# A change to a kernel

A Trainium2 kernel in raw Bass. Each change is traced through the code before it is run; then its result is given, and at the end why.

## The inputs

From the reference program:

~~~python
kernel_name = 'mk_xattn_ffn_d4_seqx_r8_e6ba6d'
~~~

The reference program's inputs, by name, type and shape:

~~~text
x: float32 [4, 256, 128]
ctx_1024: float32 [4, 512, 128]
mask_BxS2_bk0: bool [4, 512]
mask_1x1xSxS2_bk0: bool [1, 1, 256, 512]
mask_BxS2_bf1: bool [4, 512]
L0_xattn_g1: float32 [128]
L0_xattn_b1: float32 [128]
L0_xattn_g2: float32 [128]
L0_xattn_b2: float32 [128]
L0_xattn_Wq: float32 [128, 1024]
L0_xattn_Wkv: float32 [128, 2048]
L0_xattn_Wout: float32 [1024, 128]
L0_ffn_Wg: float32 [128, 8]
L0_ffn_Ws1: float32 [128, 256]
L0_ffn_Ws3: float32 [128, 256]
L0_ffn_Ws2: float32 [256, 128]
L0_ffn_We1: float32 [8, 128, 256]
L0_ffn_We3: float32 [8, 128, 256]
L0_ffn_We2: float32 [8, 256, 128]
L1_xattn_Wq: float32 [128, 128]
L1_xattn_Wk: float32 [128, 128]
L1_xattn_Wv: float32 [128, 128]
L1_xattn_Wo: float32 [128, 128]
L1_xattn_bo: float32 [128]
L1_ffn_routing_W: float32 [8, 128]
L1_ffn_expert_bias: float32 [8]
L1_ffn_sW1: float32 [128, 64]
L1_ffn_sb1: float32 [64]
L1_ffn_sW2: float32 [64, 128]
L1_ffn_sb2: float32 [128]
L1_ffn_rW1: float32 [8, 128, 64]
L1_ffn_rb1: float32 [8, 64]
L1_ffn_rW2: float32 [8, 64, 128]
L1_ffn_rb2: float32 [8, 128]
L2_xattn_Wq: float32 [128, 128]
L2_ffn_W1: float32 [8, 128, 512]
L2_ffn_b1: float32 [8, 512]
L2_ffn_W2: float32 [8, 512, 128]
L2_ffn_b2: float32 [8, 128]
L2_ffn_gate_W: float32 [128, 8]
L2_ffn_shared_W: float32 [128, 128]
L2_ffn_shared_b: float32 [128]
L2_ffn_gamma: float32 [128]
L2_ffn_beta: float32 [128]
L3_xattn_Wq: float32 [128, 128]
L3_xattn_bq: float32 [128]
L3_xattn_Wk: float32 [128, 128]
L3_xattn_bk: float32 [128]
L3_xattn_Wv: float32 [128, 128]
L3_xattn_bv: float32 [128]
L3_xattn_Wo: float32 [128, 128]
L3_xattn_bo: float32 [128]
L3_ffn_gate_w: float32 [128, 4]
L3_ffn_gate_b: float32 [4]
L3_ffn_sw1: float32 [2, 128, 512]
L3_ffn_sb1: float32 [2, 512]
L3_ffn_sw2: float32 [2, 512, 128]
L3_ffn_sb2: float32 [2, 128]
L3_ffn_rw1: float32 [4, 128, 512]
L3_ffn_rb1: float32 [4, 512]
L3_ffn_rw2: float32 [4, 512, 128]
L3_ffn_rb2: float32 [4, 128]
~~~

## The kernel

This version passes the check below. Parts that the changes do not touch are left out, as marked.

~~~python
from contextlib import ExitStack
import concourse.bass as bass
from concourse import mybir
ALU = mybir.AluOpType
ACT = mybir.ActivationFunctionType
F32 = mybir.dt.float32
U8 = mybir.dt.uint8
AX_X = mybir.AxisListType.X
P = 128
D = 128
EPS = 1e-5
FAR = 1e30
NEVER = 3.0e38
HEADS = 16
MOE = {
# ... lines 16 to 20 left out
PHASES = ["a0", "f0", "a1", "f1", "a2", "f2", "a3", "f3"]
RUNS = [(t, r) for t in PHASES for r in range(2)]
def build(nc, a, out):
    B, S, _ = a["x"].shape
    S2 = a["ctx_1024"].shape[1]
    NT, CT = S // P, S2 // P
    KV0 = S2 + S
    HALF = HEADS // 2
    ATT = {
# ... lines 30 to 33 left out
    with ExitStack() as ctx:
        def sb(name, shape, dt=F32):
            return ctx.enter_context(nc.sbuf_tensor(name, shape, dt))
# ... lines 37 to 43 left out
        w_dn = {"f1": sb("dn_f1", [P, 10, D])}
        big = sb("big", [P, 2 * 8 * 512])
        w_up["f0"] = big[:, 0:9 * 512].rearrange("p (e j f) -> p e j f", e=9, j=2)
        w_dn["f0"] = big[:, 9 * 512:9 * 768].rearrange("p (e c o) -> p e c o", e=9, c=2)
        w_up["f2"] = w_up["f3"] = big_up = big[:, 0:4096].rearrange("p (e f) -> p e f", e=8)
        w_dn["f2"] = w_dn["f3"] = big_dn = big[:, 4096:8192].rearrange("p (e c o) -> p e c o", e=8, c=4)
        w_shared2 = sb("w_shared2", [P, D])
        w_gate = {t: sb("gate_" + t, [P, MOE[t]["routed"]]) for t in MOE}
        b_gate = {"f1": sb("bgate_f1", [P, 8]), "f3": sb("bgate_f3", [P, 4])}
        b_up = {"f1": sb("bup_f1", [P, 5]), "f2": sb("bup_f2", [P, 32]), "f3": sb("bup_f3", [P, 24])}
        b_dn = {"f1": sb("bdn_f1", [9, D]), "f2": sb("bdn_f2", [8, D]), "f3": sb("bdn_f3", [6, D])}
# ... lines 55 to 57 left out
        bo = {"a1": sb("bo_a1", [P, D]), "a3": sb("bo_a3", [P, D])}
        sb2 = sb("sb2", [P, 3, D])
        ident = sb("ident", [P, P])
        rowmask = sb("rowmask", [P, 2 + HEADS])
        neg_half = sb("neg_half", [P, 6])
        pos_half = sb("pos_half", [P, 2, 8])
        bias1 = sb("bias1", [P, NT, S2])
        bias2 = sb("bias2", [P, NT, S])
        mask1_u8 = sb("mask1_u8", [P, NT, S2], U8)
        tok = sb("tok", [P, 2, CT + NT, D])
        X = tok[:, :, CT:CT + NT, :]
        nrm = sb("nrm", [P, CT + NT, D])
# ... lines 70 to 75 left out
        xnT = sb("xnT", [P, 2, S])
        mask_u8 = sb("mask_u8", [P, 2, 2, S2], U8)
        bias0 = sb("bias0", [P, KV0])
        bias3 = bias0[:, 0:S2]
        keysT = sb("keysT", [P, HALF, KV0])
        vals = sb("vals", [P, 6, 1024])
# ... lines 82 to 88 stand in the diff
        linv_wide = sb("linv_wide", [P, 2, NT, P])
        o_raw = sb("o_raw", [P, 2, S])
        oT = sb("oT", [P, HALF, S])
        hT = keysT[:, 0:4, 0:512].rearrange("p a (b c) -> p a b c", b=2)
        act_tmp = prob[:, :, 0:S]
        logit = sb("logit", [P, NT, 8])
        top8 = sb("top8", [P, NT, 8])
        cut = sb("cut", [P, NT, 8])
        rt = [sb(f"rt{i}", [P, NT, 8]) for i in range(5)]
        rsum = sb("rsum", [P, NT])
# ... lines 99 to 105 stand in the diff
        end_rstd = sb("end_rstd", [P, NT])
        ps = ctx.enter_context(nc.psum_tensor("ps", [P, 8, 512], F32))
        def sem(name):
            return ctx.enter_context(nc.semaphore(name))
# ... lines 110 to 115 left out
        names = ["stats", "rstd", "normed", "xT", "xnT", "x_done", "loaded", "vals_zeroed", "big0_loaded", "big2_loaded", "big3_loaded", "dve_step", "pool_step", "stored", "ended"]
        for t in PHASES:
            if t[0] == "a":
                names += [t + "_" + n for n in ("proj", "ev_dve", "ev_act", "qproj", "qm", "scores", "biased", "exped",
                                                "turned", "pt_dve", "y")]
                if t != "a2":
                    names += [t + "_" + n for n in ("pt_act", "av", "o_raw", "linv", "r", "oT",
                                                    "qm_act" if t == "a0" else "q_sb")]
# ... lines 124 to 134 stand in the diff
            once = {"stats": NT, "rstd": 1, "normed": NT, "xT": NT, "xnT": 1, "x_done": NT}[name]
            more = {"stats": CT + NT, "rstd": 1, "normed": CT + NT, "xT": CT, "xnT": 1}.get(name, 0)
            return once * nth(t, r) + more * min(nth(t, r), 2)
        def since(t, r, name):
            if r == 0:
                return 0
            if t == "a2":
                return {"proj": 1 + NT, "scores": NT, "biased": NT, "exped": NT, "turned": NT, "pt_dve": NT,
                        "y": NT}.get(name, 1)
            if t[0] == "a":
                nj, nch, units = len(proj_jobs(t)), HEADS // ATT[t]["hpc"], HEADS * NT
# ... lines 146 to 152 stand in the diff
                    "r_act": 3 if t == "f1" else 1}.get(name, 1)
        def proj_jobs(t, r=0):
            if t == "a0":
                keys = [(hi - lo, wkv0[:, P * c:P * c + P], kvT[:, lo:hi])
# ... lines 157 to 159 left out
            return [(S2, wqkv[t][:, 1, :], ctxT[:, r, :])] + \
                [(D, ctxT[:, r, P * k:P * k + P], wqkv[t][:, 2, :]) for k in range(CT)]
        def proj_out(t, j):
            if t == "a0":
# ... lines 164 to 166 left out
                k, half = (j - 2 * HALF) // 2, j % 2
                return vals[:, k, 512 * half:512 * half + 512], ps[:, j % 6, :]
            if j == 0:
                return keysT[:, 0, 0:S2], ps[:, 0, :]
            return vals_pad[:, j - 1, :, 0:8], ps[:, j % 6, 0:D].rearrange("p (h i) -> p h i", i=8)
# ... lines 172 to 188 left out
        def _(sp):
# ... lines 190 to 192 left out
            def rest(dst, src):
# ... lines 194 to 206 left out
            for t, l in (("a1", "L1"), ("a3", "L3")):
                wo = a[f"{l}_xattn_WoT"].rearrange("(c j i) o -> j i c o", c=4, j=4)
# ... lines 209 to 246 left out
            with sp.Fori(0, B // 2) as i:
# ... lines 248 to 265 left out
                sp.wait_ge(s["x_done"], before("f0", 1, "x_done") + NT)
# ... lines 267 to 269 left out
                sp.wait_ge(s["x_done"], before("f2", 1, "x_done") + NT)
# ... lines 271 to 274 left out
                for r in range(2):
                    sp.wait_ge(s["x_done"], before("f3", r, "x_done") + NT)
# ... lines 277 to 284 left out
        def _(pool):
            nc.gpsimd.memset(wo_pad["a1"][:], 0.0).then_inc(zeroed, 1)
            nc.gpsimd.memset(wo_pad["a3"][:], 0.0).then_inc(zeroed, 1)
# ... lines 288 to 291 left out
            nc.gpsimd.memset(bias0[:], 0.0).then_inc(zeroed, 1)
            nc.gpsimd.memset(neg_half[:], -0.5).then_inc(zeroed, 1)
            nc.gpsimd.memset(pos_half[:], 0.5).then_inc(zeroed, 1)
            nc.gpsimd.memset(ident[:], 0.0).then_inc(zeroed, 1)
# ... lines 296 to 300 left out
            for t in range(NT):
                nc.gpsimd.affine_select(out=bias2[:, t, :], in_=bias2[:, t, :], compare_op=ALU.is_ge, fill=-FAR,
                                        base=P * t, pattern=[[-1, S]], channel_multiplier=1).then_inc(consts_ready, 1)
# ... lines 304 to 312 left out
            with pool.Fori(0, B // 2):
                def root(mean_var, tmp, dst, signal):
                    nc.gpsimd.tensor_scalar(tmp, mean_var[:, :, 1], EPS, None, ALU.add).then_inc(s["pool_step"], 1)
# ... lines 316 to 319 left out
                def ready_next(t, r):
# ... lines 321 to 327 left out
                    if t == "f1":
                        pool.wait_ge(s["f1_r_mid"], since(t, r, "r_mid") + 1)
                        nc.gpsimd.tensor_tensor(rt[3][:], rt[2][:], pos_half[:], ALU.pow).then_inc(s["f1_r_pool"], 1)
                ready_next(*RUNS[0])
                for n, (t, r) in enumerate(RUNS):
                    if (t, r) == ("f0", 0):
                        pool.wait_ge(s["x_done"], before(t, r, "x_done"))
                        nc.gpsimd.memset(vals_pad, 0.0).then_inc(s["vals_zeroed"], 1)
                    if n + 1 < len(RUNS):
                        ready_next(*RUNS[n + 1])
                    if t == "f2":
                        pool.wait_ge(s["f2_e_stats"], since(t, r, "e_stats") * NT + NT)
                        root(end_mv[:], end_var[:], end_rstd[:], s["f2_e_rstd"])
                iteration_end(pool, "pool")
        @block.tensor
        def _(pe):
            mm, tr = nc.tensor.matmul, nc.tensor.transpose
# ... lines 345 to 347 left out
            for c in range(4):
                m = mm(ps[:, 0, 0:D], vals[:, c, 0:P], wo_pad["a3"][:, c, :],
# ... lines 350 to 352 left out
            def turn_x(t, r):
                ready, seen = before(t, r, "normed"), before(t, r, "xnT")
                if t == "a0":
                    for k in range(CT):
                        pe.wait_ge(s["normed"], ready + k + 1)
                        tr(ps[:, 7, P * k:P * k + P], nrm[:, k, :], ident[:]).then_inc(s["xT"], 1)
                    ready += CT + NT
                    pe.wait_ge(s["xnT"], seen + 1)
                for k in range(NT):
                    pe.wait_ge(s["normed"], ready + k + 1)
                    tr(ps[:, 7, P * k:P * k + P], nrm[:, CT + k, :], ident[:]).then_inc(s["xT"], 1)
            def route(t, r):
                if t[0] == "a":
                    return
                pe.wait_ge(s["xnT"], before(t, r, "xnT") + 1)
# ... lines 368 to 373 stand in the diff
                    if j >= 6:
                        k = j - 6
                        pe.wait_ge(s[t + ("_ev_act" if k % 2 else "_ev_dve")],
# ... lines 377 to 382 stand in the diff
                    lhsT = wq0[:, P * c:P * c + P] if t == "a0" else wqkv[t][:, 0, :]
                    rhs = kvT[:, S2:KV0] if t == "a0" else xnT[:, r, :]
                    mm(ps[:, 6 + c % 2, 0:S], lhsT, rhs, start=True, stop=True).then_inc(s[t + "_qproj"], 1)
            def attention(t, r, after):
                nk, hpc, rows = ATT[t]["nk"], ATT[t]["hpc"], ATT[t]["rows"]
                half = nk // P // 2
                nj = len(proj_jobs(t))
                pe.wait_ge(s[t + "_ev_dve"], since(t, r, "ev_dve") + (nj + 1) // 2)
# ... lines 391 to 397 stand in the diff
                                   since(t, r, "qm") + 2 * (h // 4) + h % 2 + 1)
                    else:
                        pe.wait_ge(s[t + "_qm"], since(t, r, "qm") + h + 1)
                    if u >= 2:
                        pe.wait_ge(s[t + "_biased"], since(t, r, "biased") + u - 1)
                    lhsT = qm[:, h, P * qt:P * qt + P]
                    m = mm(ps[:, 2 * (u % 2), 0:512], lhsT, kt[:, 0:512], start=True, stop=True)
                    if nk > 512:
                        m = mm(ps[:, 2 * (u % 2) + 1, 0:nk - 512], lhsT, kt[:, 512:nk], start=True, stop=True)
                    m.then_inc(s[t + "_scores"], 1)
                def turn(u):
                    pe.wait_ge(s[t + "_exped"], since(t, r, "exped") + u + 1)
                    for g in range(2):
                        if u >= 1:
                            pe.wait_ge(s[t + ("_pt_act" if g else "_pt_dve")], since(t, r, "pt_dve") + u)
                        for k in range(half):
# ... lines 414 to 445 stand in the diff
                        route(*after)
                nch = HEADS // hpc
                wo = wo0 if t == "a0" else wo_pad[t]
# ... lines 449 to 459 stand in the diff
                        .then_inc(s[t + "_proj"], 1)
                mm(ps[:, 6, 0:S], wq2[:], xnT[:, r, :], start=True, stop=True).then_inc(s[t + "_qproj"], 1)
                turn_x(*after)
                pe.wait_ge(s[t + "_qm"], since(t, r, "qm") + 1)
                pe.wait_ge(s[t + "_ev_dve"], since(t, r, "ev_dve") + 1)
                pe.wait_ge(s[t + "_ev_act"], since(t, r, "ev_act") + 1)
                for qt in range(NT):
                    mm(ps[:, 2 + qt, 0:S], qm[:, 0, P * qt:P * qt + P], keysT[:, 0, 0:S], start=True, stop=True) \
                        .then_inc(s[t + "_scores"], 1)
                for qt in range(NT):
                    pe.wait_ge(s[t + "_exped"], since(t, r, "exped") + qt + 1)
                    for k in range(qt + 1):
                        m = tr(ps[:, 4 + qt, P * k:P * k + P], prob[:, qt, P * k:P * k + P], ident[:])
                    m.then_inc(s[t + "_turned"], 1)
                route(*after)
# ... lines 475 to 481 stand in the diff
                cfg = MOE[t]
# ... lines 483 to 491 stand in the diff
                units = [(g, c) for g in range(len(groups)) for c in range(nch)]
                def up(u):
                    g, c = units[u]
                    if u >= 4:
                        pe.wait_ge(s[t + ("_h" if t == "f0" else "_act")], since(t, r, "up") + u - 3)
                    e = groups[g][0]
                    if t == "f0":
                        for j in range(2):
                            m = mm(ps[:, u % 4, S * j:S * j + S], w_up[t][:, e, j, P * c:P * c + P], xnT[:, r, :],
                                   start=True, stop=True)
                    elif t == "f1":
                        m = mm(ps[:, u % 4, 0:S], w_up[t][:, e:e + 2, :].rearrange("p a b -> p (a b)"), xnT[:, r, :],
                               start=True, stop=True)
                    else:
                        m = mm(ps[:, u % 4, 0:S], w_up[t][:, e, P * c:P * c + P], xnT[:, r, :], start=True, stop=True)
                    m.then_inc(s[t + "_up"], 1)
                def down(g):
# ... lines 509 to 515 stand in the diff
                                u = g * nch + c
                                w = w_dn[t][:, e, :] if t == "f1" else w_dn[t][:, e, c, :]
                                m = mm(ps[:, 4 + n % 2, P * k:P * k + P], hT[:, u % 8 // 2, u % 2, P * k:P * k + P], w,
# ... lines 519 to 526 stand in the diff
                    m.then_inc(s[t + "_combT"], 1)
                    pe.wait_ge(s[t + "_combT_sb"], since(t, r, "combT_sb") + 1)
                    for k in range(NT):
                        m = mm(ps[:, 6, P * k:P * k + P], combT[0:ne, P * k:P * k + P], b_dn[t][:], start=True, stop=True)
                    m.then_inc(s[t + "_b2"], 1)
                for u in range(nch):
                    up(u)
                for g in range(len(groups)):
                    for u in range(nch * (g + 1), min(nch * (g + 2), len(units))):
                        up(u)
                    down(g)
                    if g == 1 and t != "f0":
                        biases()
                    if after and g == 2:
                        turn_x(*after)
                    if after and g == 3:
                        route(*after)
            with pe.Fori(0, B // 2):
# ... lines 545 to 551 stand in the diff
                        pe.wait_ge(w_rest, n_rest[0])
                    if t[0] == "f":
                        mixture(t, r, after)
                        continue
                    pe.wait_ge(s["xnT"], before(t, r, "xnT") + (2 if t == "a0" else 1))
# ... lines 557 to 564 left out
        def _(act):
            f = nc.scalar.activation
            def attention(t, r, after):
                nk, hpc = ATT[t]["nk"], ATT[t]["hpc"]
                half = nk // P // 2
                U = HEADS * NT
# ... lines 571 to 584 stand in the diff
                    if c >= 2:
                        act.wait_ge(s[t + "_oT"], since(t, r, "oT") + c - 1)
                    nc.scalar.copy(o_raw[:, c % 2, :], ps[:, 6, 0:S]).then_inc(s[t + "_o_raw"], 1)
                for i in range(U + 7):
                    if i < U:
# ... lines 590 to 596 left out
                    if i >= 6 and (i - 6) % (NT * hpc) == NT * hpc - 1 and (i - 6) // (NT * hpc) < HEADS // hpc:
                        copy_out((i - 6) // (NT * hpc))
            def ready_tokens(t, r):
                n = before(t, r, "xT")
                if t == "a0":
# ... lines 602 to 605 left out
                    f(kvT[:, S2:KV0], ps[:, 7, 0:S], ACT.Identity, bias=gb0[:, 3:4], scale=gb0[:, 2:3]) \
                        .then_inc(s["xnT"], 1)
                    return
                act.wait_ge(s["xT"], n + NT)
                nc.scalar.copy(xnT[:, r, :], ps[:, 7, 0:S]).then_inc(s["xnT"], 1)
            def ready_router(t, r):
                if t == "f0":
                    act.wait_ge(s[t + "_logit"], since(t, r, "logit") + 1)
                    f(rt[1][:], logit[:], ACT.Exp, scale=-1.0).then_inc(s[t + "_r_act"], 1)
                elif t == "f1":
                    act.wait_ge(s[t + "_logit"], since(t, r, "logit") + 1)
                    f(rt[1][:], logit[:], ACT.Abs).then_inc(s[t + "_r_act"], 1)
                    act.wait_ge(s[t + "_r_act"], since(t, r, "r_act") + 1)
                    f(rt[1][:], rt[1][:], ACT.Exp, scale=-1.0).then_inc(s[t + "_r_act"], 1)
                    act.wait_ge(s[t + "_r_act"], since(t, r, "r_act") + 2)
                    f(rt[1][:], rt[1][:], ACT.Ln, bias=1.0).then_inc(s[t + "_r_act"], 1)
# ... lines 622 to 631 stand in the diff
                        ready_tokens(*after)
                    if after and u == (5 * nch if t == "f0" else 4 * nch + nch // 2):
                        ready_router(*after)
                    e, c = groups[u // nch][0], u % nch
                    act.wait_ge(s[t + "_up"], since(t, r, "up") + u + 1)
                    h = hT[:, u % 8 // 2, u % 2, :]
                    if t == "f0":
                        if u >= 4:
                            act.wait_ge(s[t + "_h"], since(t, r, "h") + u - 3)
                        f(act_tmp[:, u % 4, :], ps[:, u % 4, 0:S], ACT.Silu).then_inc(s[t + "_act"], 1)
# ... lines 642 to 644 left out
                    col = e // 2 if t == "f1" else e * nch + c
                    f(h, ps[:, u % 4, 0:S], {"f1": ACT.Silu, "f2": ACT.Gelu, "f3": ACT.Relu}[t],
                      bias=b_up[t][:, col:col + 1]).then_inc(s[t + "_act"], 1)
            with act.Fori(0, B // 2):
                ready_tokens(*RUNS[0])
                for n, (t, r) in enumerate(RUNS):
                    after = RUNS[n + 1] if n + 1 < len(RUNS) else None
# ... lines 652 to 654 left out
                    if t == "a2":
                        act.wait_ge(s[t + "_proj"], since(t, r, "proj") + 1 + NT)
                        nc.scalar.copy(vals[:, 2, 0:S], ps[:, 1, 0:S]).then_inc(s[t + "_ev_act"], 1)
                    else:
                        nj = len(proj_jobs(t))
                        if t == "a1":
                            act.wait_ge(s["vals_zeroed"], 1)
                        for j in range(1, nj, 2):
                            act.wait_ge(s[t + "_proj"], since(t, r, "proj") + j + 1)
                            dst, src = proj_out(t, j)
                            nc.scalar.copy(dst, src).then_inc(s[t + "_ev_act"], 1)
                    if t == "a0":
# ... lines 667 to 681 left out
                    else:
                        act.wait_ge(s[t + "_qproj"], since(t, r, "qproj") + 1)
                        if t == "a3":
                            f(o_raw[:, 0, :], ps[:, 6, 0:S], ACT.Identity, bias=bqk3[:, 0:1]).then_inc(s[t + "_q_sb"], 1)
                        else:
                            nc.scalar.copy(o_raw[:, 0, :], ps[:, 6, 0:S]).then_inc(s[t + "_q_sb"], 1)
# ... lines 688 to 690 left out
        def _(dve):
# ... lines 692 to 698 left out
            v.tensor_tensor(bo["a3"][:], bo["a3"][:], ps[:, 0, 0:D], ALU.add).then_inc(setup_dve, 1)
            dve.wait_ge(setup_dve, 2)
            step = [0]
            def link(ins):
                step[0] += 1
                ins.then_inc(s["dve_step"], 1)
                dve.wait_ge(s["dve_step"], step[0])
            def spread(src, lo, hi):
                for k in range(lo, hi):
                    ins = v.bn_stats(stats[:, k, :], src[:, k, :])
# ... lines 709 to 711 left out
            def normed(src, lo, hi, n_rstd):
                dve.wait_ge(s["rstd"], n_rstd)
                for k in range(lo, hi):
                    v.tensor_scalar(nrm[:, k, :], src[:, k, :], mv[:, k, 0:1], rstd[:, k:k + 1], ALU.subtract, ALU.mult) \
                        .then_inc(s["normed"], 1)
            def ready_spread(t, r):
                if nth(t, r) >= 2:
                    dve.wait_ge(s["x_done"], NT * (nth(t, r) - 1))
                dve.wait_ge(s["xT"], before(t, r, "xT"))
                if t == "a0":
# ... lines 722 to 724 left out
            def ready_normed(t, r):
                n, m = before(t, r, "rstd"), before(t, r, "normed")
                if t != "a0":
# ... lines 728 to 733 left out
            def ready_context(t, r):
                if t != "a0":
                    return
                dve.wait_ge(s["xT"], before(t, r, "xT") + CT)
                if r == 1:
                    dve.wait_ge(s["a0_qproj"], HALF)
                v.tensor_scalar(kvT[:, 0:S2], ps[:, 7, 0:S2], gb0[:, 0:1], gb0[:, 1:2], ALU.mult, ALU.add) \
                    .then_inc(s["xnT"], 1)
            def attention(t, r, after):
                nk, hpc, rows, scale = (ATT[t][x] for x in ("nk", "hpc", "rows", "scale"))
                half = nk // P // 2
                U = HEADS * NT
                def add_bias(u):
                    dve.wait_ge(s[t + "_scores"], since(t, r, "scores") + u + 1)
                    if u >= 4:
# ... lines 749 to 764 stand in the diff
                    hs = slice(hpc * c, hpc * c + hpc)
                    link(v.reciprocal(linv[:, hs, :], lsum[:, hs, :]))
                    if c >= 2:
                        dve.wait_ge(s[t + "_r"], since(t, r, "r") + c - 1)
                    for qt in range(NT):
                        ins = v.tensor_copy(linv_wide[:, c % 2, qt, :].rearrange("p (h r) -> p h r", h=hpc),
                                            linv[:, hs, qt:qt + 1].broadcast_to([P, hpc, rows]))
                    ins.then_inc(s[t + "_linv"], 1)
                def scale_out(c):
                    dve.wait_ge(s[t + "_r"], since(t, r, "r") + c + 1)
                    dve.wait_ge(s[t + "_o_raw"], since(t, r, "o_raw") + c + 1)
                    v.tensor_tensor(oT[:, c, :], o_raw[:, c % 2, :], ps[:, 6, S:2 * S], ALU.mult).then_inc(s[t + "_oT"], 1)
                w = NT * hpc
                for i in range(U + 8):
# ... lines 779 to 792 left out
                    if i >= 3 and (i - 3) % w == w - 1 and (i - 3) // w < HEADS // hpc:
                        inverse((i - 3) // w)
                    if i >= 7 and (i - 7) % w == w - 1 and (i - 7) // w < HEADS // hpc:
                        scale_out((i - 7) // w)
                if t != "a0":
                    for k in range(NT):
# ... lines 799 to 805 stand in the diff
                ready_spread(*after)
                dve.wait_ge(s[t + "_proj"], since(t, r, "proj") + 1)
                v.tensor_copy(keysT[:, 0, 0:S], ps[:, 0, 0:S]).then_inc(s[t + "_ev_dve"], 1)
                dve.wait_ge(s[t + "_qproj"], since(t, r, "qproj") + 1)
                v.tensor_copy(qm[:, 0, :], ps[:, 6, 0:S]).then_inc(s[t + "_qm"], 1)
                ready_normed(*after)
                for qt in range(NT):
                    dve.wait_ge(s[t + "_scores"], since(t, r, "scores") + qt + 1)
                    v.tensor_tensor_reduce(out=prob[:, qt, 0:S], in0=ps[:, 2 + qt, 0:S], in1=bias2[:, qt, :],
                                           scale=-float(D ** -0.5), scalar=NEVER, op0=ALU.add, op1=ALU.min,
                                           accum_out=negmax[:, qt:qt + 1]).then_inc(s[t + "_biased"], 1)
# ... lines 817 to 823 stand in the diff
                link(v.reciprocal(linv[:, 0, :], lsum[:, 0, :]))
                for qt in range(NT):
                    dve.wait_ge(s[t + "_y"], since(t, r, "y") + qt + 1)
                    v.scalar_tensor_tensor(out=X[:, r, qt, :], in0=ps[:, qt, 0:D], scalar=linv[:, 0, qt:qt + 1],
                                           in1=X[:, r, qt, :], op0=ALU.mult, op1=ALU.add).then_inc(s["x_done"], 1)
                ready_weights(*after)
            def ready_logits(t, r):
                if t[0] == "a":
                    return
                E = MOE[t]["routed"]
                if E < 8:
                    link(v.memset(logit[:], -1e38))
                fixed = 1.0 / 3.0 if t == "f0" else MOE[t]["fixed"]
                v.memset(comb[:, r], fixed)
                dve.wait_ge(s[t + "_logits"], since(t, r, "logits") + 1)
                lg = ps[:, 7, 0:8 * NT].rearrange("p (k e) -> p k e", e=8)[:, :, 0:E]
                if t in b_gate:
                    for k in range(NT):
                        ins = v.tensor_tensor(logit[:, k, 0:E], b_gate[t][:], lg[:, k, :], ALU.add)
# ... lines 843 to 848 stand in the diff
                link(ins)
                if t in ("f2", "f3"):
                    for k in range(NT):
                        ins = v.tensor_scalar(rt[1][:, k, :], logit[:, k, :], top8[:, k, 0:1], None, ALU.subtract)
                    ins.then_inc(s[t + "_r_mid"], 1)
                link(v.memset(top8[:, :, 2:8], NEVER))
                for k in range(NT):
                    ins = v.match_replace(cut[:, k, :], top8[:, k, :], logit[:, k, :], -NEVER)
                link(ins)
                link(v.tensor_tensor(rt[0][:], cut[:], logit[:], ALU.not_equal))
            def ready_weights(t, r):
                if t[0] == "a":
                    return
                E = MOE[t]["routed"]
                if t == "f0":
                    dve.wait_ge(s[t + "_r_act"], since(t, r, "r_act") + 1)
                    link(v.tensor_scalar(rt[2][:], rt[1][:], 1.0, None, ALU.add))
                    link(v.reciprocal(rt[3][:], rt[2][:]))
                elif t == "f1":
                    dve.wait_ge(s[t + "_r_act"], since(t, r, "r_act") + 3)
                    v.scalar_tensor_tensor(out=rt[2][:], in0=logit[:], scalar=0.0, in1=rt[1][:], op0=ALU.max,
                                           op1=ALU.add).then_inc(s[t + "_r_mid"], 1)
                    dve.wait_ge(s["f1_r_pool"], since("f1", r, "r_pool") + 1)
                else:
                    dve.wait_ge(s[t + "_r_act"], since(t, r, "r_act") + 1)
                if t == "f1":
                    v.tensor_tensor(comb[:, r, :, 0:E], rt[3][:, :, 0:E], rt[0][:, :, 0:E], ALU.mult).then_inc(s[t + "_comb"], 1)
                else:
                    link(v.tensor_tensor(rt[4][:], rt[3][:], rt[0][:], ALU.mult))
                    link(v.tensor_reduce(rsum[:], (rt[3] if t == "f3" else rt[4])[:], AX_X, ALU.add))
                    link(v.reciprocal(rinv[:], rsum[:]))
                    for k in range(NT):
                        ins = v.tensor_scalar(comb[:, r, k, 0:E], rt[4][:, k, 0:E], rinv[:, k:k + 1],
                                              1.0 / 3.0 if t == "f0" else 1.0, ALU.mult, ALU.mult)
                    ins.then_inc(s[t + "_comb"], 1)
                dve.wait_ge(s[t + "_comb"], since(t, r, "comb") + 1)
            def mixture(t, r, after):
                groups, nch = expert_groups(t), MOE[t]["chunks"]
# ... lines 887 to 898 stand in the diff
                        dve.wait_ge(s[t + "_down"], since(t, r, "down") + down_before(t, u))
                    v.tensor_tensor(hT[:, u % 8 // 2, u % 2, :], act_tmp[:, u % 4, :], ps[:, u % 4, S:2 * S], ALU.mult) \
                        .then_inc(s[t + "_h"], 1)
                def add_expert(n, e):
                    dve.wait_ge(s[t + "_down"], since(t, r, "down") + n + 1)
                    for k in range(NT):
                        if n >= 1:
                            dve.wait_ge(s[t + "_y_used"], since(t, r, "y_used") + NT * (n - 1) + k + 1)
                        last = t == "f0" and n == ne - 1
                        v.scalar_tensor_tensor(out=total[:, k, :], in0=ps[:, 4 + n % 2, P * k:P * k + P],
                                               scalar=comb[:, r, k, e:e + 1], in1=total[:, k, :], op0=ALU.mult,
                                               op1=ALU.add).then_inc(s["x_done" if last else t + "_y_used"], 1)
                def turned_weights():
                    dve.wait_ge(s[t + "_combT"], since(t, r, "combT") + 1)
                    v.tensor_copy(combT[0:ne, :], ps[0:ne, 6, 0:S]).then_inc(s[t + "_combT_sb"], 1)
                if t == "f0":
                    for u in range(nch):
                        hidden(u)
                for g in range(len(groups)):
                    if t == "f0":
                        for u in range(nch * (g + 1), min(nch * (g + 2), nch * len(groups))):
                            hidden(u)
                    for i, e in enumerate(groups[g]):
# ... lines 922 to 926 left out
                    if g == 1 and t != "f0":
# ... lines 928 to 932 left out
                if t == "f0":
                    return
                dve.wait_ge(s[t + "_b2"], since(t, r, "b2") + 1)
                dve.wait_ge(s[t + "_y_used"], since(t, r, "y_used") + NT * ne)
                for k in range(NT):
                    ins = v.tensor_tensor(total[:, k, :], total[:, k, :], ps[:, 6, P * k:P * k + P], ALU.add)
                    if t == "f2":
                        link(ins)
                    else:
                        ins.then_inc(s["x_done"], 1)
                if t == "f2":
                    for k in range(NT):
                        ins = v.bn_stats(end_stats[:, k, :], acc[:, k, :])
                    link(ins)
                    for k in range(NT):
                        v.bn_aggr(end_mv[:, k, :], end_stats[:, k, :]).then_inc(s["f2_e_stats"], 1)
                    dve.wait_ge(s["f2_e_rstd"], since("f2", r, "e_rstd") + 1)
                    for k in range(NT):
                        ins = v.tensor_scalar(acc[:, k, :], acc[:, k, :], end_mv[:, k, 0:1], end_rstd[:, k:k + 1],
                                              ALU.subtract, ALU.mult)
                    for j, op in ((1, ALU.mult), (2, ALU.add)):
                        link(ins)
                        for k in range(NT):
                            ins = v.tensor_tensor(acc[:, k, :], acc[:, k, :], sb2[:, j, :], op)
                    link(ins)
                    for k in range(NT):
                        v.tensor_tensor(X[:, r, k, :], X[:, r, k, :], acc[:, k, :], ALU.add).then_inc(s["x_done"], 1)
            with dve.Fori(0, B // 2):
# ... lines 961 to 965 left out
                for n, (t, r) in enumerate(RUNS):
                    after = RUNS[n + 1] if n + 1 < len(RUNS) else None
                    dve.wait_ge(s["x_done"], before(t, r, "x_done"))
# ... lines 969 to 979 left out
                        v.tensor_scalar(bias0[:, 0:S2], mask_u8[:, r, 0 if t == "a0" else 1, :], -1.0, FAR, ALU.add, ALU.mult)
                    for j in range(0, len(proj_jobs(t)), 2):
                        dve.wait_ge(s[t + "_proj"], since(t, r, "proj") + j + 1)
                        dst, src = proj_out(t, j)
                        if t == "a3" and j == 0:
                            ins = v.tensor_scalar(dst, src, bqk3[:, 1:2], None, ALU.add)
                        else:
                            ins = v.tensor_copy(dst, src)
                        ins.then_inc(s[t + "_ev_dve"], 1)
                    if t == "a0":
                        for c in range(0, HALF, 2):
                            dve.wait_ge(s[t + "_qproj"], since(t, r, "qproj") + c + 1)
                            for j in range(2):
                                v.tensor_scalar(qm[:, 2 * c + j, :], ps[:, 6, 0:S], rowmask[:, j:j + 1], None, ALU.mult) \
                                    .then_inc(s[t + "_qm"], 1)
                    else:
                        dve.wait_ge(s[t + "_q_sb"], since(t, r, "q_sb") + 1)
                        for h in range(HEADS):
                            v.tensor_scalar(qm[:, h, :], o_raw[:, 0, :], rowmask[:, 2 + h:3 + h], None, ALU.mult) \
                                .then_inc(s[t + "_qm"], 1)
# ... lines 1000 to 1028 left out
~~~

## The check

Each version is built for the chip and then run in the instruction-level simulator with its race detector on. The run must end, and the outputs must be finite and agree with the reference within bounds. A version can fail by a data race, a semaphore race, a deadlock, NaN or inf, wrong values, a read of memory that it has not written, or a refusal by the build. The simulator fills memory that was never written with NaN and refuses most reads of bytes that still belong to an earlier tile. The race detector takes semaphore waits and drains, with what follows from them, as order. Queue order serves between TensorE's matmuls and transposes, except in the row-tile case below; on another engine it does not order a compute instruction's write after an earlier compute instruction's read, whatever the distance. It also counts as data races, when nothing orders them, two engines on one PSUM bank and 32-partition quadrant, reads included; two matmuls from different row tiles of one tiling mode into one bank and quadrant; and two Pool instructions in which different Q7 cores both read or both write the same 16 partitions, the cores being counted from each operand's start partition. A wait on an engine's compute instruction covers its earlier compute instructions. Most reads of SBUF or PSUM bytes last written under another tensor's name are refused, padding included.

## Change 1, to the kernel above

~~~diff
--- before.py
+++ after.py
@@ -82,7 +82,7 @@
         vals_pad = vals[:, 0:2, :].rearrange("p a b -> p (a b)").rearrange("p (k h r) -> p k h r", k=CT, h=HEADS)
         qm = sb("qm", [P, HEADS, S])
         prob = sb("prob", [P, 4, KV0])
-        probT = sb("probT", [P, 2, 6, S])
+        probT = sb("probT", [P, 24, P])
         negmax = sb("negmax", [P, HEADS * NT])
         lsum = sb("lsum", [P, HEADS, NT])
         linv = sb("linv", [P, HEADS, NT])
@@ -99,7 +99,8 @@
         rinv = sb("rinv", [P, NT])
         comb = sb("comb", [P, 2, NT, 10])
         combT = sb("combT", [16, S])
-        acc, gl = (o_raw[:, j, :].rearrange("p (k d) -> p k d", d=D) for j in range(2))
+        acc = o_raw[:, 0, :].rearrange("p (k d) -> p k d", d=D)
+        gl = sb("gl", [P, 2, NT, D])
         end_stats = sb("end_stats", [P, NT, 6])
         end_mv = sb("end_mv", [P, NT, 2])
         end_var = sb("end_var", [P, NT])
@@ -124,11 +125,21 @@
             else:
                 names += [t + "_" + n for n in ("logits", "logit", "r_act", "comb", "up", "act", "down", "y_used")]
                 names += ["f0_h"] if t == "f0" else [t + "_" + n for n in ("combT", "combT_sb", "b2", "r_mid")]
-        names += ["f1_r_pool", "f2_sh", "f2_sh_used", "f2_gl", "f2_e_stats", "f2_e_rstd"]
+        names += ["f1_r_pool", "f2_sh", "f2_gl", "f2_e_stats", "f2_e_rstd"]
         s = {n: sem(n) for n in names}
         nums = sorted(x.num for x in s.values())
         assert nums == list(range(nums[0], nums[0] + len(nums)))
         block = ctx.enter_context(nc.Block())
+        def unit(t, u):
+            c, rest = divmod(u, NT * ATT[t]["hpc"])
+            qt, j = divmod(rest, ATT[t]["hpc"])
+            return c * ATT[t]["hpc"] + j, qt
+        def turned_at(t, u):
+            n = ATT[t]["nk"] // P
+            return u % (24 // n) * n
+        def contracted(t, u):
+            old = u - 24 // (ATT[t]["nk"] // P)
+            return old // ATT[t]["hpc"] + 1 if old >= 0 else 0
         def nth(t, r):
             return RUNS.index((t, r))
         def before(t, r, name):
@@ -146,7 +157,7 @@
                 return {"proj": nj, "ev_dve": (nj + 1) // 2, "ev_act": nj // 2, "qproj": HALF if t == "a0" else 1,
                         "q_sb": 1, "qm": HALF if t == "a0" else HEADS, "qm_act": HALF, "scores": units,
                         "biased": units, "exped": units, "turned": 2 * units, "pt_dve": units, "pt_act": units,
-                        "av": HEADS, "y": NT}.get(name, nch)
+                        "av": units // ATT[t]["hpc"], "y": NT}.get(name, nch)
             groups = expert_groups(t)
             ne, units = first_of(groups, len(groups)), len(groups) * MOE[t]["chunks"]
             return {"up": units, "act": units, "h": units, "down": ne, "y_used": NT * (ne - (t == "f0")),
@@ -368,6 +379,10 @@
                 for k in range(NT):
                     m = mm(ps[:, 7, 8 * k:8 * k + MOE[t]["routed"]], xnT[:, r, P * k:P * k + P], w_gate[t][:],
                            start=True, stop=True)
+                if t == "f2":
+                    for k in range(NT):
+                        m = mm(ps[:, 7, S + P * k:S + P * k + P], xnT[:, r, P * k:P * k + P], w_shared2[:],
+                               start=True, stop=True)
                 m.then_inc(s[t + "_logits"], 1)
             def projections(t, r):
                 for j, (n, lhsT, rhs) in enumerate(proj_jobs(t, r)):
@@ -377,6 +392,8 @@
                                    since(t, r, "ev_act" if k % 2 else "ev_dve") + k // 2 + 1)
                     mm(ps[:, j % 6, 0:n], lhsT, rhs, start=True, stop=True).then_inc(s[t + "_proj"], 1)
             def q_projection(t, r):
+                if nth(t, r):
+                    pe.wait_ge(s["x_done"], before(t, r, "x_done"))
                 for c in range(HALF if t == "a0" else 1):
                     if c >= 2:
                         pe.wait_ge(s[t + ("_qm_act" if c % 2 else "_qm")], since(t, r, "qm") + 2 * (c // 2))
@@ -391,7 +408,7 @@
                 pe.wait_ge(s[t + "_ev_act"], since(t, r, "ev_act") + nj // 2)
                 U = HEADS * NT
                 def scores(u):
-                    h, qt = u // NT, u % NT
+                    h, qt = unit(t, u)
                     kt = keysT[:, h // 2, :] if t == "a0" else keysT[:, 0, :]
                     if t == "a0":
                         pe.wait_ge(s[t + ("_qm_act" if h // 2 % 2 else "_qm")],
@@ -414,32 +431,35 @@
                             kk = g * half + k
                             m = tr(ps[:, 4 + g, P * k:P * k + P], prob[:, u % 4, P * kk:P * kk + P], ident[:])
                         m.then_inc(s[t + "_turned"], 1)
-                def av(h):
-                    pe.wait_ge(s[t + "_pt_dve"], since(t, r, "pt_dve") + NT * (h + 1))
-                    pe.wait_ge(s[t + "_pt_act"], since(t, r, "pt_act") + NT * (h + 1))
-                    c, row = h // hpc, rows * (h % hpc)
-                    if h == 0:
-                        pe.wait_ge(s[t + "_qm"], since(t, r, "qm") + HEADS // 2 if t == "a0" else HEADS)
+                def av(g):
+                    (c, qt), units = divmod(g, NT), range(hpc * g, hpc * g + hpc)
+                    pe.wait_ge(s[t + "_pt_dve"], since(t, r, "pt_dve") + units[-1] + 1)
+                    pe.wait_ge(s[t + "_pt_act"], since(t, r, "pt_act") + units[-1] + 1)
+                    if g == 0:
+                        pe.wait_ge(s[t + "_qm"], since(t, r, "qm") + (HEADS // 2 if t == "a0" else HEADS))
                         if t == "a0":
                             pe.wait_ge(s[t + "_qm_act"], since(t, r, "qm_act") + HEADS // 2)
-                    if h % hpc == 0 and c >= 1:
+                    if qt == 0 and c >= 1:
                         pe.wait_ge(s[t + "_oT"], since(t, r, "oT") + c)
                     for k in range(nk // P):
-                        v = vals[:, k, 64 * h:64 * h + 64] if t == "a0" else vals_pad[:, k, h, :]
-                        m = mm(ps[row:row + rows, 6, 0:S], v, probT[:, h % 2, k, :], start=(k == 0), stop=(k == nk // P - 1))
+                        for j, u in enumerate(units):
+                            h = hpc * c + j
+                            val = vals[:, k, 64 * h:64 * h + 64] if t == "a0" else vals_pad[:, k, h, :]
+                            m = mm(ps[rows * j:rows * j + rows, 6, P * qt:P * qt + P], val,
+                                   probT[:, turned_at(t, u) + k, :], start=(k == 0), stop=(k == nk // P - 1))
                     m.then_inc(s[t + "_av"], 1)
-                    if h % hpc == hpc - 1:
+                    if qt == NT - 1:
                         pe.wait_ge(s[t + "_linv"], since(t, r, "linv") + c + 1)
-                        for qt in range(NT):
-                            m = tr(ps[:, 6, S + P * qt:S + P * qt + P], linv_wide[:, c % 2, qt, :], ident[:])
+                        for q in range(NT):
+                            m = tr(ps[:, 6, S + P * q:S + P * q + P], linv_wide[:, c % 2, q, :], ident[:])
                         m.then_inc(s[t + "_r"], 1)
                 for i in range(U + 5):
                     if i < U:
                         scores(i)
                     if 3 <= i < U + 3:
                         turn(i - 3)
-                    if i >= 6 and i % 2 == 0:
-                        av((i - 6) // 2)
+                    if i >= 5 and (i - 5) % hpc == hpc - 1:
+                        av((i - 5) // hpc)
                     if after and i == 17:
                         turn_x(*after)
                     if after and i == 25:
@@ -449,11 +469,12 @@
                 pe.wait_ge(s[t + "_oT"], since(t, r, "oT") + nch)
                 for qt in range(NT):
                     for c in range(nch):
-                        m = mm(ps[:, 0, P * qt:P * qt + P], oT[:, c, P * qt:P * qt + P], wo[:, c, :],
+                        m = mm(ps[:, 6, P * qt:P * qt + P], oT[:, c, P * qt:P * qt + P], wo[:, c, :],
                                start=(c == 0), stop=(c == nch - 1))
                     m.then_inc(s[t + "_y"], 1)
             def attention2(r, after):
                 t = "a2"
+                pe.wait_ge(s["x_done"], before(t, r, "x_done"))
                 mm(ps[:, 0, 0:S], wq2[:], ctxT[:, r, 0:S], start=True, stop=True).then_inc(s[t + "_proj"], 1)
                 for k in range(NT):
                     mm(ps[:, 1, P * k:P * k + P], ctxT[:, r, P * k:P * k + P], wq2[:], start=True, stop=True) \
@@ -475,7 +496,7 @@
                 for qt in range(NT):
                     pe.wait_ge(s[t + "_pt_dve"], since(t, r, "pt_dve") + qt + 1)
                     for k in range(qt + 1):
-                        m = mm(ps[:, qt, 0:D], probT[:, qt, k, 0:P], vals[:, 2, P * k:P * k + P],
+                        m = mm(ps[:, qt, 0:D], probT[:, NT * qt + k, :], vals[:, 2, P * k:P * k + P],
                                start=(k == 0), stop=(k == qt))
                     m.then_inc(s[t + "_y"], 1)
             def mixture(t, r, after):
@@ -483,9 +504,6 @@
                 ne, nch = cfg["routed"] + cfg["shared"], cfg["chunks"]
                 if t == "f2":
                     pe.wait_ge(s["big2_loaded"], N_BIG)
-                    for k in range(NT):
-                        m = mm(ps[:, 6, P * k:P * k + P], xnT[:, r, P * k:P * k + P], w_shared2[:], start=True, stop=True)
-                    m.then_inc(s["f2_sh"], 1)
                 if t == "f3":
                     pe.wait_ge(s["big3_loaded"], N_BIG)
                 groups = expert_groups(t)
@@ -509,7 +527,9 @@
                     pe.wait_ge(s[t + ("_h" if t == "f0" else "_act")], since(t, r, "up") + nch * (g + 1))
                     for i, e in enumerate(groups[g]):
                         n = first_of(groups, g) + i
-                        if n >= 2:
+                        if n < 2 and r == 1 and (t == "f0" or ne < 2 + n):
+                            pe.wait_ge(s["x_done"], before(t, r, "x_done"))
+                        elif n >= 2 or r == 1:
                             pe.wait_ge(s[t + "_y_used"], since(t, r, "y_used") + NT * (n - 1))
                         for k in range(NT):
                             for c in range(nch):
@@ -519,8 +539,7 @@
                                        start=(c == 0), stop=(c == nch - 1))
                         m.then_inc(s[t + "_down"], 1)
                 def biases():
-                    if t == "f2":
-                        pe.wait_ge(s["f2_sh_used"], since("f2", r, "sh_used") + 1)
+                    pe.wait_ge(s["x_done"], before(t, r, "x_done"))
                     pe.wait_ge(s[t + "_comb"], since(t, r, "comb") + 1)
                     for k in range(NT):
                         m = tr(ps[0:ne, 6, P * k:P * k + P], comb[:, r, k, 0:ne], ident[:])
@@ -545,7 +564,7 @@
                 turn_x(*RUNS[0])
                 for n, (t, r) in enumerate(RUNS):
                     after = RUNS[n + 1] if n + 1 < len(RUNS) else None
-                    if n:
+                    if n and RUNS[n - 1][0][0] == "f" and t[0] == "a":
                         pe.wait_ge(s["x_done"], before(t, r, "x_done"))
                     if t == "f0":
                         pe.wait_ge(s["big0_loaded"], N_BIG0)
@@ -571,14 +590,15 @@
                 def exps(u):
                     act.wait_ge(s[t + "_biased"], since(t, r, "biased") + u + 1)
                     p = prob[:, u % 4, 0:nk]
-                    f(p, p, ACT.Exp, bias=negmax[:, u:u + 1], scale=-1.0, accum_out=lsum[:, u // NT, u % NT:u % NT + 1]) \
+                    h, qt = unit(t, u)
+                    f(p, p, ACT.Exp, bias=negmax[:, u:u + 1], scale=-1.0, accum_out=lsum[:, h, qt:qt + 1]) \
                         .then_inc(s[t + "_exped"], 1)
                 def copy_turned(u):
-                    h, qt = u // NT, u % NT
+                    at = turned_at(t, u)
                     act.wait_ge(s[t + "_turned"], since(t, r, "turned") + 2 * u + 2)
-                    if h >= 2:
-                        act.wait_ge(s[t + "_av"], since(t, r, "av") + h - 1)
-                    nc.scalar.copy(probT[:, h % 2, half:2 * half, P * qt:P * qt + P],
+                    if contracted(t, u):
+                        act.wait_ge(s[t + "_av"], since(t, r, "av") + contracted(t, u))
+                    nc.scalar.copy(probT[:, at + half:at + 2 * half, :],
                                    ps[:, 5, 0:half * P].rearrange("p (k q) -> p k q", q=P)).then_inc(s[t + "_pt_act"], 1)
                 def copy_out(c):
                     act.wait_ge(s[t + "_r"], since(t, r, "r") + c + 1)
@@ -622,10 +642,10 @@
                 elif t[0] == "f":
                     act.wait_ge(s[t + "_r_mid"], since(t, r, "r_mid") + 1)
                     f(rt[3][:], rt[1][:], ACT.Exp).then_inc(s[t + "_r_act"], 1)
+                if t == "f2":
+                    act.wait_ge(s["f2_sh"], since("f2", r, "sh") + 1)
+                    f(gl[:, r], gl[:, r], ACT.Gelu).then_inc(s["f2_gl"], 1)
             def mixture(t, r, after):
-                if t == "f2":
-                    act.wait_ge(s["f2_sh_used"], since("f2", r, "sh_used") + 1)
-                    f(gl[:], gl[:], ACT.Gelu).then_inc(s["f2_gl"], 1)
                 groups, nch = expert_groups(t), MOE[t]["chunks"]
                 for u in range(len(groups) * nch):
                     if after and u == 3 * nch:
@@ -749,16 +769,16 @@
                         dve.wait_ge(s[t + "_turned"], since(t, r, "turned") + 2 * (u - 3))
                     b = 2 * (u % 2)
                     sc = ps[:, b:b + 2, :].rearrange("p b n -> p (b n)")[:, 0:nk]
-                    bias = {"a0": bias0[:], "a1": bias1[:, u % NT, :], "a3": bias3[:]}[t]
+                    bias = {"a0": bias0[:], "a1": bias1[:, unit(t, u)[1], :], "a3": bias3[:]}[t]
                     v.tensor_tensor_reduce(out=prob[:, u % 4, 0:nk], in0=sc, in1=bias, scale=-scale, scalar=NEVER,
                                            op0=ALU.add, op1=ALU.min, accum_out=negmax[:, u:u + 1]) \
                         .then_inc(s[t + "_biased"], 1)
                 def copy_turned(u):
-                    h, qt = u // NT, u % NT
+                    at = turned_at(t, u)
                     dve.wait_ge(s[t + "_turned"], since(t, r, "turned") + 2 * u + 1)
-                    if h >= 2:
-                        dve.wait_ge(s[t + "_av"], since(t, r, "av") + h - 1)
-                    v.tensor_copy(probT[:, h % 2, 0:half, P * qt:P * qt + P],
+                    if contracted(t, u):
+                        dve.wait_ge(s[t + "_av"], since(t, r, "av") + contracted(t, u))
+                    v.tensor_copy(probT[:, at:at + half, :],
                                   ps[:, 4, 0:half * P].rearrange("p (k q) -> p k q", q=P)).then_inc(s[t + "_pt_dve"], 1)
                 def inverse(c):
                     dve.wait_ge(s[t + "_exped"], since(t, r, "exped") + NT * hpc * (c + 1))
@@ -799,7 +819,7 @@
                         link(v.tensor_tensor(X[:, r, k, :], X[:, r, k, :], bo[t][:], ALU.add))
                 dve.wait_ge(s[t + "_y"], since(t, r, "y") + NT)
                 for k in range(NT):
-                    v.tensor_tensor(X[:, r, k, :], X[:, r, k, :], ps[:, 0, P * k:P * k + P], ALU.add) \
+                    v.tensor_tensor(X[:, r, k, :], X[:, r, k, :], ps[:, 6, P * k:P * k + P], ALU.add) \
                         .then_inc(s["x_done"], 1)
             def attention2(r, after):
                 t = "a2"
@@ -817,7 +837,7 @@
                 for qt in range(NT):
                     dve.wait_ge(s[t + "_turned"], since(t, r, "turned") + qt + 1)
                     n = P * (qt + 1)
-                    v.tensor_copy(probT[:, qt, 0:qt + 1, 0:P], ps[:, 4 + qt, 0:n].rearrange("p (k q) -> p k q", q=P)) \
+                    v.tensor_copy(probT[:, NT * qt:NT * qt + qt + 1, :], ps[:, 4 + qt, 0:n].rearrange("p (k q) -> p k q", q=P)) \
                         .then_inc(s[t + "_pt_dve"], 1)
                 ready_logits(*after)
                 dve.wait_ge(s[t + "_exped"], since(t, r, "exped") + NT)
@@ -843,6 +863,10 @@
                 else:
                     ins = v.tensor_copy(logit[:, :, 0:E], lg)
                 ins.then_inc(s[t + "_logit"], 1)
+                if t == "f2":
+                    for k in range(NT):
+                        ins = v.tensor_tensor(gl[:, r, k, :], sb2[:, 0, :], ps[:, 7, S + P * k:S + P * k + P], ALU.add)
+                    ins.then_inc(s["f2_sh"], 1)
                 dve.wait_ge(s[t + "_logit"], since(t, r, "logit") + 1)
                 for k in range(NT):
                     ins = v.max(top8[:, k, :], logit[:, k, :])
@@ -887,12 +911,8 @@
                 ne = first_of(groups, len(groups))
                 total = acc if t == "f2" else X[:, r]
                 if t == "f2":
-                    dve.wait_ge(s["f2_sh"], since("f2", r, "sh") + 1)
-                    for k in range(NT):
-                        ins = v.tensor_tensor(gl[:, k, :], sb2[:, 0, :], ps[:, 6, P * k:P * k + P], ALU.add)
-                    ins.then_inc(s["f2_sh_used"], 1)
                     dve.wait_ge(s["f2_gl"], since("f2", r, "gl") + 1)
-                    link(v.tensor_scalar(acc[:], gl[:], 0.5, None, ALU.mult))
+                    link(v.tensor_scalar(acc, gl[:, r], 0.5, None, ALU.mult))
                 def hidden(u):
                     dve.wait_ge(s[t + "_act"], since(t, r, "act") + u + 1)
                     if u >= 8:
~~~

### Trace

1. The hunks in order.
- `probT` becomes `[P, 24, P]`, again 3072 floats.
- `acc` keeps `o_raw[:, 0]`; `gl` becomes its own tensor `[P, 2, NT, D]`, 2 KiB per partition if NT = 2.
- `f2_sh_used` goes; `unit`, `turned_at` and `contracted` arrive; the `av` count becomes units // hpc.
- `route` adds shared matmuls into bank 7, columns S to 2S.
- `q_projection` and `attention2` gain `x_done` waits.
- `av` goes per (c, qt) group; y moves from bank 0 to bank 6, and so does its DVE reader.
- `attention2` and its DVE copy index the new `probT`.
- In `mixture`, the shared matmuls leave, `down` gets waits for r = 1, and `biases` waits on `x_done`.
- The main PE loop waits on `x_done` only from an f run to an a run.
- ACT and DVE use the new unit order; Gelu moves to `ready_router`, the gl add to `ready_logits`.

2. Sizes. `vals` holds six key chunks, `vals_pad` is 2048 = CT·16·rows, and `wo_pad` has four chunks. This fits S2 = 512, S = 256, CT = 4, NT = 2; a0 has nk 768, hpc 2, rows 64; a1 and a3 have nk 512, hpc 4, rows 32. `ATT` itself is not printed. The 2 KiB growth is small and the space total cannot be formed.

3. Does the `probT` ring deadlock or get overwritten early? In a0 the ring has 4 units. Copy of u = 4 waits for av 1 (units 0, 1); u = 6 waits for av 2. PE issues av(0) at i = 6 and turn(5), which needs copy 4, at i = 8. In a1 the ring has 6: u = 6 waits for av 1 (i = 8) and u = 10 for av 2 (i = 12), while turn(11), needing copy 10, comes at i = 14. The last trip is i = 36: av(15) in a0, av(7) in a1, so 16 and 8 increments match `units // ATT[t]["hpc"]`. The ring holds.

4. Interleaved accumulation in `av`: for each k the heads j write partitions `rows * j` in bank 6. The Trainium skill's PSUM page clears bits per bank and written quadrant; rows 64 or 32 give each head its own quadrants, so one start does not clear another's bits. The qt = 1 start clears bits of the finished qt = 0 columns only, and their data stays. `_oT` guards reuse of the bank when c advances.

5. y in bank 6: PE first waits `_oT` for nch, which covers the DVE multiply and, through `_o_raw`, the ACT copy. DVE reads after `_y` reaches NT. The next bank 6 writers, `q_projection`, `attention2` and `biases`, each follow an `x_done` wait. That is closed for a0, a1 and a3.

6. Projections of a second a run write banks 0 to 5 ahead of the `x_done` wait. Banks 0-3: turn(31) waited `_exped` 32, which follows `_biased` 32. Banks 4 and 5: the last av waited `_pt_dve` and `_pt_act` for unit 31. No stale reader remains there.

7. The shared path: `route` for f2 signals `_logits` on the last shared matmul; DVE then writes `gl[:, r]` and signals `f2_sh`; ACT waits `f2_sh`, applies Gelu in place and signals `f2_gl`; DVE waits that before filling `acc`. Bank 7 is written next by `turn_x`, behind `normed`, a later DVE instruction. `acc` reuse in r = 1 follows the DVE's `x_done` wait. Every new read of `gl` has a writer under its own name.

8. New `down` waits for r = 1, with banks `4 + n % 2`. `b_dn` for f2 has 8 rows and for f3 6, contracted with `combT[0:ne]`, so ne is even and n = 0 waits `since - NT`, which covers expert ne − 2, the last user of bank 4. For f0 (9 experts) the `x_done` branch is taken. And f1? `bdn_f1` is `[9, D]`, so ne = 9. Then `since` is 18, and n = 0 waits `18 + 2 * (0 - 1)` = 16, which covers experts 0 to 7. Expert 8 of r = 0 was in bank 4, since 8 % 2 = 0.

9. Does anything else order that expert 8 read? `elif n >= 2 or r == 1` is the branch taken, as `ne < 2 + n` is 9 < 2. The main loop no longer waits, because f1 r0 to f1 r1 is f to f. `down(0)` waits `_act`, which ACT raises after `_up`; neither depends on DVE's expert 8 accumulate. The `x_done` wait in `biases` comes only at g == 1. So the matmul into `ps[:, 4, ...]` is unordered with the DVE `scalar_tensor_tensor` reading the same columns. This is a data race within one bank and quadrants.

10. The a to f transition at a2: a2 keeps y at `ps[:, qt, 0:D]`, banks 0 and 1, read by DVE into X. After a2 r1 the loop reaches f2 r0: the condition needs a previous f run, so no wait is made. `mixture` waits only `big2_loaded`, and those loads follow f0 r1's `x_done`. `up(0)` has u < 4, so no wait, and writes `ps[:, 0, 0:S]`; `up(1)` writes bank 1. PE's last DVE waits are `_pt_dve` and those inside `route`, all ahead of the y reads. This is a second unordered pair, over the same columns.

11. Remaining f to f reuse: banks 0 to 3 in r = 1 are safe because `down` waited `_act` or `_h` for every unit. ACT's `hT` writes wait `_up`, which follows the old downs on PE.

12. Weighing: no deadlock, illegal operand or unwritten read shows in the printed lines. Two orderings are missing for every schedule, first in f1 r1 (bank 4) and then in f2 r0 (banks 0 and 1). The race detector should report the PE write against the DVE read before values are compared.

Verdict before the run: it fails with a data race (chance of passing: 4 in 100).

### Result

The version failed with a data race.

~~~text
PsumBankConflict: PSUM bank conflict (core 0): PE WRITE(ps) and the earlier DVE READ(ps) both use PSUM bank 4, partitions 0-31, and nothing orders them: the earlier instruction is DVE instruction #806 and engine PE is only synchronized with DVE instructions through #804.
Prior Instruction I-7966 : DVE TensorScalarPtr wait:S[f1_y_used]>=16 out=[dt.float32@tok_set+640:[[1536, 128], [1, 128]]] in=[dt.float32@ps_set+2176:[[4096, 128], [1, 128]], dt.float32@comb_set+17:[[40, 128], [1, 1]], dt.float32@tok_set+640:[[1536, 128], [1, 128]]] op0=AluOpType.mult reverse0=False op1=AluOpType.add reverse1=False apply_transpose=False is_tensor_scalar_addr=False is_scalar_tensor_tensor=True is_tensor_tensor_scan=False negate_second_output=False  update:S[f1_y_used]++1
Current Instruction I-3141 :  PE Matmult wait:S[f1_y_used]>=16 out=[dt.float32@ps_set+2048:[[4096, 128], [1, 128]]] in=[dt.float32@dn_f1_set+1024:[[1280, 128], [1, 128]], dt.float32@keysT_set:[[6144, 128], [1, 128]]] start_tensor_calc=True stop_tensor_calc=True tile_size=(128, 128) tile_position=(0, 0) 
~~~

## Trying a fix

Steps 8 and 9 found this: PE's I-3141 waits `f1_y_used` >= 16, reaching DVE #804, while #806 is expert 8's k = 1 read of bank 4. The wait must reach 18. Step 10's a2 to f2 gap, banks 0 and 1, needs an `x_done` wait too.

~~~diff
--- before.py
+++ after.py
@@ -504,4 +504,6 @@
                 ne, nch = cfg["routed"] + cfg["shared"], cfg["chunks"]
                 if t == "f2":
+                    if r == 0:
+                        pe.wait_ge(s["x_done"], before(t, r, "x_done"))
                     pe.wait_ge(s["big2_loaded"], N_BIG)
                 if t == "f3":
@@ -531,5 +533,5 @@
                             pe.wait_ge(s["x_done"], before(t, r, "x_done"))
                         elif n >= 2 or r == 1:
-                            pe.wait_ge(s[t + "_y_used"], since(t, r, "y_used") + NT * (n - 1))
+                            pe.wait_ge(s[t + "_y_used"], since(t, r, "y_used") + NT * max(n - 1, 0))
                         for k in range(NT):
                             for c in range(nch):
~~~

For r = 1 the first two experts now wait for every r = 0 accumulate, whatever the parity of `ne`; counts for n >= 2 stay. The f2 wait at r = 0 covers the a2 y reads before `up(0)`. Both awaited counts come from DVE work whose PE inputs are already issued, so neither should deadlock, and no space is added. The remaining risk is a fault in a3, f3 or left-out lines that the first error hid. Chance of passing: 80 in 100.

The patched version passed the check.

The pass confirms that the two hunks together suffice in the simulator; the patched version was not run on a chip. The wait for 18 cures the bank 4 race; the f2 `x_done` wait closes step 10's pair, but no run tested it alone. In f2 and f3, whose `ne` is even, n = 0 now waits for ordinal ne − 1 too, which its own bank does not need. "expert 8's k = 1 read" should be ordinal 8: `comb_set+17` is expert 7.

## Why change 1 failed

A bank may be rewritten only after its last reader, so the count must reach the last ordinal of the same bank parity; at n = 0 in r = 1, `since + NT * (n - 1)` does so only for an even `ne`. The old `if n:` wait on `x_done` had ordered this reuse. A chip is exposed too: by the Trainium skill's PSUM page, a TensorE write and a VectorE read of one bank and quadrant at the same time raise PSUM_COLLISION and spoil the read; whether they overlap was not run.

The trace in hindsight. The trace's forecast was right, and steps 8 and 9 decided it. One slip is in step 10: "PE's last DVE waits are `_pt_dve` and those inside `route`". The only wait printed in `route` is on `xnT`, which ACT raises for f2; the conclusion does not need it. Steps 8 and 9 also say expert where they mean ordinal; the write's `dn_f1_set+1024` makes n = 0 expert 8. Step 4 says that the qt = 1 start clears the bits of the qt = 0 columns only; it clears those of the whole bank in its quadrants, which is harmless because no other group is open there.

Step 10's second fault, banks 0 and 1 from a2 into f2, was never reached in the failing version, so it is likely but not shown by a run. Step 10's remark on the big2 loads rests partly on left-out lines.

To carry over. When a run-wide wait is replaced by a per-bank count over alternating PSUM banks, compute the last user of each bank for odd and for even item counts, and check the last reader at every phase boundary that lost the wait.
